# A change to a kernel

A Trainium2 kernel in raw Bass. Each change is traced through the code before it is run; then its result is given, and at the end why.

## The inputs

From the reference program:

~~~python
kernel_name = 'mk_gnn_resnorm_d2_gnn_r8_e627a1'
~~~

The reference program's inputs, by name, type and shape:

~~~text
x: float32 [6250, 64]
src: int32 [206250]
dst: int32 [206250]
edge_attr_64: float32 [206250, 64]
edge_type_4: int32 [206250]
L0_gnn_W1_w: float32 [64, 64]
L0_gnn_W1_b: float32 [64]
L0_gnn_W2_w: float32 [64, 64]
L0_gnn_W2_b: float32 [64]
L0_gnn_W_att_w: float32 [64, 64]
L0_gnn_W_att_b: float32 [64]
L0_gnn_a: float32 [128, 1]
L1_gnn_W_fc: float32 [64, 64]
L1_gnn_W_fcr: float32 [64, 64]
L1_gnn_loop_W: float32 [64, 64]
~~~

## The kernel

This version passes the check below. Parts that the changes do not touch are left out, as marked.

~~~python
import concourse.bass as bass
from concourse import mybir
from contextlib import ExitStack
P = 128
D = 64
N = 6250
E = 206250
TPC = 4
CH = TPC * P
NCH = -(-E // (2 * CH))
HT = NCH * TPC
HALF = HT * P
T = 2 * HT
SPC = 2 * TPC
NT = -(-N // P)
NPAD = NT * P
ACCW = NPAD + P
GT = 7
NG = NT // GT
PAIRS = -(-GT // 2)
XW = D + 2
BIG = float(2.0 ** 100)
NW = 32
META = 12
UNROLL = 8
HEAD = 2 * UNROLL
NZ = 8
BLK = -(-T // P)
AIDED = [k for k in range(2 * NZ - 1, NCH - 2, NZ)]
HW = P // 2
def lagged(m, u, lag):
    d = u - lag
    return m * UNROLL + d, d % 4, m * (UNROLL // 4) + d // 4, d % 2, m * (UNROLL // 2) + d // 2
def ring(m, u, lag):
    d = u - lag
    return d % NZ, m * (UNROLL // NZ) + d // NZ
def live(m, k):
    return not isinstance(m, int) or 0 <= k < NCH
def late(m, count):
    return not isinstance(m, int) or count > 0
def run_steps(eng, lags, step, ahead=0):
    total = NCH + lags
    loops = (NCH - HEAD - ahead) // UNROLL
    for s in range(HEAD):
        step(s // UNROLL, s % UNROLL)
    with eng.Fori(HEAD // UNROLL, HEAD // UNROLL + loops) as m:
        for u in range(UNROLL):
            step(m, u)
    for s in range(HEAD + loops * UNROLL, total):
        step(s // UNROLL, s % UNROLL)
def edge_loads(m, k):
    if not isinstance(m, int):
        return 2
    left = min(max(E - HALF - k * CH, 0), CH)
    return 1 + (left >= P) + (left % P > 0)
def whole_slots(m, k):
    return [s for s in range(SPC) if s % 2 == 0 or not isinstance(m, int) or HALF + k * CH + s // 2 * P < E]
assert HEAD + (NCH - HEAD) // UNROLL * UNROLL <= (E - HALF) // CH
def aided(k):
    return k in AIDED
class Chain:
    def __init__(self, eng, sem, base=0):
        self.eng, self.sem, self.base, self.n = eng, sem, base, 0
    def __call__(self, ins):
        ins.then_inc(self.sem, 1)
        self.n += 1
        self.eng.wait_ge(self.sem, self.base + self.n)
def gnn_kernel(nc, x, src, dst, edge_attr, edge_type, W1, b1, W2, b2, Watt, batt, a, Wfc, Wfcr, loopW, out):
    f32, i32, u32, bf16 = mybir.dt.float32, mybir.dt.int32, mybir.dt.uint32, mybir.dt.bfloat16
    ALU, ACT, AX = mybir.AluOpType, mybir.ActivationFunctionType, mybir.AxisListType
    ds = bass.ds
    xtab = nc.dram_tensor("xtab", (NPAD, XW), f32).ap()
    htab = nc.dram_tensor("htab", (NPAD, D), f32).ap()
    negd = nc.dram_tensor("negd", (2 * HALF,), bf16).ap()
    sdd = nc.dram_tensor("sdd", (NPAD,), f32).ap()
    ctx = ExitStack()
    with ctx:
        def sb(name, shape, dt=f32):
            return ctx.enter_context(nc.sbuf_tensor(name, shape, dt))
        def sem(name):
            return ctx.enter_context(nc.semaphore(name))
# ... lines 82 to 87 left out
        acc = [sb("accA", [P, ACCW]), sb("accB", [P, ACCW])]
        xs = sb("xs", [P, NT, D])
        hh = sb("hh", [P, 2, NT * D])
        hs = hh[:, 0, :].rearrange("p (t c) -> p t c", c=D)
        hl = hh[:, 1, :].rearrange("p (t c) -> p t c", c=D)
        xtb = hh[:, :, :].rearrange("p a b -> p (a b)")[:, 0:NT * XW].rearrange("p (t c) -> p t c", c=XW)
        ident = sb("ident", [P, P])
        pick = sb("pick", [P, 2, P])
        iota = sb("iota", [P, P])
        iota_i = sb("iota_i", [P, P], i32)
        ones = sb("ones", [1, P])
        tiny = sb("tiny", [P, 1])
        zero = sb("zero", [P, 1])
        W1b = sb("W1b", [D + 1, D + 1])
        b2b = sb("b2b", [P, D])
        W2d = sb("W2d", [P, P])
        WHd = sb("WHd", [P, P])
        WLd = sb("WLd", [P, P])
        WRd = sb("WRd", [P, P])
        loopS = sb("loopS", [D, D])
        wl = sb("wl", [D, 8 * D + 1 + 2])
        wW1 = wl[:, 0:D]
        wW2, wWfc, wWfcr = (wl[:, i * D:(i + 2) * D] for i in (1, 3, 5))
        wAtt = wl[:, 7 * D:8 * D + 1]
        wa = wl[:, 8 * D + 1:8 * D + 3]
        bndM = sb("bndM", [P, 2])
        cont = sb("cont", [P, 1], bf16)
        join = sb("join", [P, 8])
        landed = sb("landed", [P, XW])
        src_row = sb("src_row", [1, P], i32)
        zring = sb("zring", [P, NZ * SPC * XW])
        NF = 10560 - 4 * SPC * XW
        arena = sb("arena", [P, NF])
        at = [0]
        def carve(n, dt=f32):
            w = n if dt in (f32, i32, u32) else -(-n // 2)
            ap = arena[:, at[0]:at[0] + w]
            at[0] += w
            assert at[0] <= NF
            return ap if dt == f32 else ap.bitcast(dt)
        relb = sb("relb", [P, SPC])
        z = [zring[:, i * SPC * XW:(i + 1) * SPC * XW] for i in range(NZ)]
        z0 = [t.rearrange("p (s c) -> p s c", c=XW) for t in z]
        z1 = [t[:, 0:SPC * D].rearrange("p (s c) -> p s c", c=D) for t in z]
        neg = [sb(f"neg{i}", [P, CH + 1], bf16) for i in range(4)]
        M = [carve(CH) for _ in range(2)]
# ... lines 134 to 150 left out
        merged = [carve(GT * P) for _ in range(2)]
        edge_more = carve(2 * CH)
        small = [sb(f"small{i}", [P, 5 * GT]) for i in range(2)]
        prodT = sb("prodT", [P, PAIRS * P])
# ... lines 155 to 158 left out
        def carve1(n):
            ap = big[:, at1[0]:at1[0] + n]
            at1[0] += n
            assert at1[0] <= ACCW
            return ap
# ... lines 164 to 167 left out
        Y = carve1(CH)
        V = [carve1(SPC * P).rearrange("p (s c) -> p s c", c=P) for _ in range(2)]
        assert at1[0] <= ACCW
        x1T = big[:, 2 * CH:2 * CH + NG * PAIRS * P]
        at[0] = 0
        reach2 = carve(2 * NCH)[0:1, :].rearrange("p (h k) -> p h k", h=2)
        drow = carve(HT * 2 + 1, i32)
        negs = carve(HT * 2, bf16)
        rows_dst = carve(BLK * P, i32).rearrange("p (b j) -> p b j", j=P)
        rowf = carve(BLK * P).rearrange("p (b j) -> p b j", j=P)
        dT = carve(T)
        rows_src = hh[:, :, :].rearrange("p a b -> p (a b)")[:, NT * XW:NT * XW + BLK * P].bitcast(i32).rearrange(
            "p (b j) -> p b j", j=P)
        XG = 25
        xv = acc[0][:, 0:XG * D].rearrange("p (t c) -> p t c", c=D)
        xvd = big[:, NT * D:2 * NT * D].rearrange("p (t c) -> p t c", c=D)
        vsd = sb("vsd", [P, 2, D + 1])
        v_const = sb("v_const", [P, 2])
        node_sum = sb("node_sum", [P, 2, NT])
        sd_nodes = sb("sd_nodes", [P, NT])
        ps = ctx.enter_context(nc.psum_tensor("ps", [P, 8 * 512], f32))
        def bank(i, a=0, b=512):
            return ps[:, i * 512 + a:i * 512 + b]
# ... lines 191 to 218 left out
        s_sdl = sem("sdst_everywhere")
        s_xpad = sem("x_padding_set")
        s_xtb = sem("xtab_built")
        s_xtd = sem("xtab_stored")
        s_dve = sem("dve_chain")
        layers = []
        both_layers = (
            *(f"neg_loaded_{i}" for i in range(4)), *(f"z_loaded_{i}" for i in range(NZ)),
            "fwd_done", "max_done", "drop_ready", "bnd_done", "fac_product", "fac_ready",
            "onehot_ready", "sum_done", "acc_done", "merged_0", "merged", "n_product", "sum_ready", "rows_done",
            "dve_epi", "centred", "squared", "var_ready", "std_ready", "join_product", "join_done", "join_ready", "join_exp", "rows_low", "rows_high", "rows_kept", "row_list")
        own = (("xn_ready", "prodT", "prodTs", "w2_product", "x1_ready", "x1_kept", "x1T", "x1Ts", "h_product", "hl_product",
                "h_ready", "hl_ready", "h_stored", "layer_done"),
               ("den_out", "share_ready", "mean_ready", "root_ready"))
        for L in range(2):
            layers.append({n: sem(f"{n}{L}") for n in both_layers + own[L]})
        s_sdst_edge = sem("sdst_of_edges")
        s_score = sem("scores_ready")
        s_score_spread = sem("scores_spread")
        s_score_turned = sem("scores_turned")
        s_max_turned = sem("maxima_turned")
        s_exponent = sem("exponents_ready")
        s_exp = sem("exp_ready")
        s_score_part = sem("score_parts_done")
        s_edge_loaded = [sem(f"edge_loaded_{i}") for i in range(4)]
        s_edge_turned = sem("edges_turned")
# ... lines 245 to 251 left out
        s_sum_h_eh = sem("h_plus_eh")
# ... lines 253 to 255 left out
        NCONST = 22
        s_apart = sem("apart")
        def apart(eng):
            eng.sem_inc(s_apart, 1)
        block = ctx.enter_context(nc.Block())
        def v3(t):
            return t.rearrange("p (t c) -> p t c", c=D)
        def spread(t):
            return t.unsqueeze(2).to_broadcast([P, GT, D])
        def chunk_meta(eng, k, count):
            _, got = nc.values_load_multi_w_load_instructions(
                meta[0:1, ds(k * META, count)], engines=[eng.engine], min_val=0, max_val=N,
                skip_runtime_bounds_check_because="dst values, N for padding, or a difference of two")
            return got
        def table(t, k):
            return t[:, ds(k * SPC, SPC)]
        @block.sync
        def _(sp):
            def tiles_of(rows_, arr, done):
                whole = E // P // P * P
                nb, rest = whole // P, E // P - whole
                sp.dma_start(rows_[:, 0:nb, :], arr[0:whole * P].rearrange("(b q j) -> q b j", q=P, j=P)).then_inc(done, 16)
                sp.dma_start(rows_[0:rest, nb, :],
                             arr[whole * P:(whole + rest) * P].rearrange("(q j) -> q j", j=P)).then_inc(done, 16)
                sp.dma_start(rows_[rest:rest + 1, nb, 0:E % P],
                             arr[(whole + rest) * P:E].rearrange("(q j) -> q j", q=1)).then_inc(done, 16)
# ... lines 282 to 292 left out
            for i, lo in enumerate(range(0, NT, XG)):
                hi = min(lo + XG, NT)
                sp.wait_ge(s_xpart, 1 + i)
                sp.wait_ge(s_xtb, 1 + i)
                sp.dma_start(xtab.rearrange("(p t) c -> p t c", p=P)[:, lo:hi, :], xtb[:, lo:hi, :]).then_inc(s_xtd, 16)
            sp.wait_ge(s_const, 4)
            EP = T
# ... lines 300 to 314 left out
            sp.wait_ge(s_xpart, 2)
            sp.dma_start(sdst[:, 0:NPAD], sdd.rearrange("(o n) -> o n", o=1).to_broadcast([P, NPAD])).then_inc(s_sdl, 16)
            sp.wait_ge(s_negs, 1)
            sp.dma_start(negd.rearrange("(p e) -> p e", p=P), negs).then_inc(s_negd, 16)
            sp.wait_ge(s_negd, 16)
            sp.dma_start(cont[:, :], negd[HALF:HALF + 1].rearrange("(a b) -> a b", b=1).to_broadcast([P, 1])).then_inc(s_cont, 16)
            def list_rows(L, i):
                first = HALF + AIDED[0] * CH + 3 * P
                sp.dma_start(src_row[:, :],
                             src[ds(i * (NZ * CH) + first, P)].rearrange("(a e) -> a e", a=1)).then_inc(L["row_list"], 16)
            def fetch_rows(L, tab, w, i):
                sp.wait_ge(L["row_list"], i * 16 + 16)
                for half, done in enumerate(("rows_low", "rows_high")):
                    if not isinstance(i, int):
                        sp.wait_ge(L["rows_kept"], 2 * i + half - 1)
                    apart(sp)
                    for lo in range(half * HW, (half + 1) * HW, 8):
                        _, at_ = nc.values_load_multi_w_load_instructions(
                            src_row[0:1, lo:lo + 8], engines=[sp.engine], min_val=0, max_val=N - 1,
                            skip_runtime_bounds_check_because="src holds node numbers")
                        for p in range(8):
                            sp.dma_start(landed[lo + p:lo + p + 1, 0:w], tab[ds(at_[p], 1), :]).then_inc(L[done], 16)
            def help_gather(L, tab, w):
                list_rows(L, 0)
                fetch_rows(L, tab, w, 0)
                with sp.Fori(1, len(AIDED)) as i:
                    list_rows(L, i)
                    fetch_rows(L, tab, w, i)
            sp.wait_ge(s_xtd, 32)
            help_gather(layers[0], xtab, XW)
            with sp.Fori(0, NG) as g:
                sp.wait_ge(layers[0]["h_ready"], g + 1)
                sp.dma_start(htab[ds(g * (GT * P), GT * P), :].rearrange("(t p) c -> p t c", p=P),
                             hs[:, ds(g * GT, GT), :]).then_inc(layers[0]["h_stored"], 16)
            sp.wait_ge(layers[0]["h_stored"], 16 * NG)
            help_gather(layers[1], htab, D)
            for g in range(NG):
                sp.wait_ge(layers[1]["rows_done"], g + 1)
                full = min(GT, (N - g * GT * P) // P)
                sp.dma_start(out[g * GT * P:(g * GT + full) * P, :].rearrange("(t p) c -> p t c", p=P),
# ... lines 355 to 359 left out
        def _(g):
# ... lines 361 to 367 left out
            g.affine_select(out=ident[:, :], in_=ident[:, :], compare_op=ALU.not_equal, fill=1.0,
                            base=0, pattern=[[-1, P]], channel_multiplier=1).then_inc(s_const, 1)
            g.iota(iota_i[:, :], pattern=[[1, P]], base=0, channel_multiplier=0).then_inc(s_const, 1)
            for t, value in ((ones[:, :], 1.0), (zring.rearrange("p (s c) -> p s c", c=XW)[:, :, D:D + 1], 1.0), (zero[:, :], 0.0), (tiny[:, :], 1e-30), (WRd[:, :], 0.0), (bndM[:, :], -BIG), (neg[0][:, CH:CH + 1], 0.0),
                             (neg[1][:, CH:CH + 1], 0.0), (neg[2][:, CH:CH + 1], 0.0), (neg[3][:, CH:CH + 1], 0.0), (W1b[:, :], 0.0), (xs[:, NT - 1, :], 0.0),
                             (W2d[:, :], 0.0), (WHd[:, :], 0.0), (WLd[:, :], 0.0)):
                g.memset(t, value).then_inc(s_const, 1)
            g.memset(xtb[:, :, D:D + 1], 1.0).then_inc(s_xones, 1)
            def gather(L, first, last, tab, zz, w, freed):
                for k in range(first, last):
                    if k >= NZ:
                        g.wait_ge(freed, k - NZ + 1)
                    for s in whole_slots(k // UNROLL, k)[:SPC - aided(k)]:
                        rows_ = min(E - (HALF + k * CH + s // 2 * P), P) if s % 2 else P
                        g.indirect_dma_start(zz[k % NZ][0:rows_, s, 0:w], None, tab[:, :],
                                             bass.IndirectOffsetOnAxis(ap=srcT[0:rows_, k * SPC + s:k * SPC + s + 1], axis=0)
                                             ).then_inc(L[f"z_loaded_{k % NZ}"], 16)
            g.wait_ge(s_srcT, 1)
            gather(layers[0], 0, NZ, x, z0, D, layers[0]["sum_done"])
            g.wait_ge(s_xtd, 32)
            gather(layers[0], NZ, NCH, xtab, z0, XW, layers[0]["sum_done"])
            def merge(L, t, rows_):
                if t < NG:
                    if t >= 2:
                        g.wait_ge(L["n_product"], t - 1)
                    cols = slice(t * GT * P, (t + 1) * GT * P)
                    g.tensor_tensor(merged[t % 2][0:rows_, :], acc[0][0:rows_, cols], acc[1][0:rows_, cols], ALU.add).then_inc(L["merged"], 1)
            L = layers[0]
            g.wait_ge(s_x, 32)
            g.wait_ge(s_w, 160)
            for t in range(NG):
                g.tensor_tensor(hs[:, t * GT:(t + 1) * GT, :], xs[:, t * GT:(t + 1) * GT, :],
                                b2b[:, :].unsqueeze(1).to_broadcast([P, GT, D]), ALU.add).then_inc(s_root, 1)
            g.wait_ge(L["merged_0"], 1)
            merge(L, 1, D + 1)
            for t in range(NG):
                if t >= 2:
                    g.wait_ge(L["centred"], t - 1)
                g.wait_ge(s_root, t + 1)
                g.wait_ge(L["xn_ready"], t + 1)
                g.tensor_tensor(v3(summed[t % 2]), hs[:, t * GT:(t + 1) * GT, :], v3(share[t % 2]), ALU.add).then_inc(L["sum_ready"], 1)
                merge(L, t + 2, D + 1)
            g.wait_ge(L["h_stored"], 16 * NG)
            gather(layers[1], 0, NCH, htab, z1, D, s_sum_h_eh)
            L = layers[1]
            for t in range(NG + 2):
                q, f = t - 1, t - 2
                if t < NG:
                    g.wait_ge(L["share_ready"], t + 1)
                    cell = v3(prod[t % 2])[:, 0:GT, :]
                    g.tensor_tensor(cell, cell, hl[:, t * GT:(t + 1) * GT, :], ALU.add).then_inc(L["sum_ready"], 1)
                if f >= 0:
                    g.wait_ge(L["root_ready"], f + 1)
                    g.tensor_tensor(hs[:, f * GT:(f + 1) * GT, :], v3(ybuf[f % 2]), spread(small[f % 2][:, 4 * GT:5 * GT]),
                                    ALU.mult).then_inc(L["rows_done"], 1)
                if 0 <= q < NG:
                    g.wait_ge(L["mean_ready"], q + 1)
                    y = v3(ybuf[q % 2])
                    g.tensor_tensor(y, y, spread(small[q % 2][:, GT:2 * GT]), ALU.subtract).then_inc(L["centred"], 1)
        @block.scalar
        def _(act):
# ... lines 429 to 443 left out
            act.dma_start(xs[0:N - full, NT - 1, :], x[full:N, :]).then_inc(s_x, 16)
            act.activation(acc[1][:, :], zero[:, :].to_broadcast([P, ACCW]), ACT.Copy).then_inc(s_clear, 1)
            act.wait_ge(s_xtb, 2)
            act.activation(acc[0][:, :], zero[:, :].to_broadcast([P, ACCW]), ACT.Copy).then_inc(s_clear, 1)
            def exp_fac(L, m, u, lag):
                k, s4, n4, _, _ = lagged(m, u, lag)
                if live(m, k):
                    act.wait_ge(L["fac_product"], k + 1)
                    if late(m, n4):
                        act.wait_ge(L["acc_done"], (k - 3) * SPC)
                    act.activation(fac[:, 2 * s4:2 * s4 + 2], bank(7, 0, 2), ACT.Exp,
                                   scale=-1.0).then_inc(L["fac_ready"], 1)
            def load_flags(L, m, u, lag):
                k, s4, n4, _, _ = lagged(m, u, lag)
                if live(m, k):
                    if late(m, n4):
                        act.wait_ge(L["max_done"], k - 3)
                    for h in range(2):
                        part = negd[ds(h * HALF + k * CH, CH)].rearrange("(a e) -> a e", a=1)
                        act.dma_start(neg[s4][h * D:(h + 1) * D, 0:CH], part.to_broadcast([D, CH])).then_inc(L[f"neg_loaded_{s4}"], 16)
            def load_edges(m, u, lag):
                load_flags(layers[1], m, u, lag)
                k, s4, n4, _, _ = lagged(m, u, lag)
                if live(m, k):
                    if late(m, n4):
                        act.wait_ge(s_edge_turned, k - 3)
                    by_half = ed[s4].rearrange("p (i h c) -> p i h c", i=TPC, h=2)
                    for h in range(2):
                        left = E - HALF - k * CH if h and isinstance(m, int) else CH
                        whole, rest = min(max(left, 0), CH) // P, min(max(left, 0), CH) % P
                        if whole:
                            act.dma_start(by_half[:, 0:whole, h, :], edge_attr[ds(h * HALF + k * CH, whole * P), :].rearrange(
                                "(i p) c -> p i c", p=P)).then_inc(s_edge_loaded[s4], 16)
                        if rest:
                            act.dma_start(by_half[0:rest, whole, h, :], edge_attr[E - rest:E, :]).then_inc(s_edge_loaded[s4], 16)
            def keep_rows(L, m, u, zz, w, freed):
                for lag, half, done in ((-2, 0, "rows_low"), (1, 1, "rows_high")):
                    k, _, _, _, _ = lagged(m, u, lag)
                    if (u - lag) % NZ == NZ - 1 and (not isinstance(m, int) or aided(k)):
                        i = m - 1 if half == 0 else m - 2
                        act.wait_ge(L[done], (i + 1) * (16 * HW))
                        act.wait_ge(freed, k - NZ + 1)
                        act.activation(zz[NZ - 1][half * HW:(half + 1) * HW, SPC - 1, 0:w], landed[half * HW:(half + 1) * HW, 0:w],
                                       ACT.Copy).then_inc(L["rows_kept"], 1)
            def step0(m, u):
                L = layers[0]
                keep_rows(L, m, u, z0, XW, L["sum_done"])
                k, _, _, s2, n2 = lagged(m, u, 4)
                if live(m, k):
                    act.wait_ge(s_exponent, k + 1)
                    if late(m, n2):
                        act.wait_ge(L["onehot_ready"], (k - 1) * SPC)
                    act.activation(pe_[:, s2 * SPC:(s2 + 1) * SPC], pd[:, s2 * SPC:(s2 + 1) * SPC], ACT.Exp).then_inc(s_exp, 1)
                k, s4, _, _, _ = lagged(m, u, 2)
                if live(m, k):
                    act.wait_ge(s_score, k + 1)
                    if late(m, k):
                        act.wait_ge(s_score_turned, k)
                    act.activation(eb.rearrange("p (s c) -> p s c", c=D),
                                   es[:, s4 * SPC:(s4 + 1) * SPC].unsqueeze(2).to_broadcast([P, SPC, D]),
                                   ACT.Copy).then_inc(s_score_spread, 1)
                exp_fac(L, m, u, 3)
                load_flags(L, m, u, 0)
            act.wait_ge(s_tab, 1)
            run_steps(act, 6, step0)
            def join_exp(L):
                act.wait_ge(L["join_ready"], 1)
                act.activation(join[:, 6:8], join[:, 4:6], ACT.Exp).then_inc(L["join_exp"], 1)
            def square_and_root(L, t):
                act.wait_ge(L["centred"], t + 1)
                if t >= 2:
                    act.wait_ge(L["var_ready"], t - 1)
                act.activation(square[t % 2], ybuf[t % 2], ACT.Square).then_inc(L["squared"], 1)
                act.wait_ge(L["var_ready"], t + 1)
                act.activation(small[t % 2][:, 4 * GT:5 * GT], small[t % 2][:, 3 * GT:4 * GT], ACT.Sqrt).then_inc(L["std_ready"], 1)
            L = layers[0]
            join_exp(L)
            for t in range(NG + 2):
                q, r = t - 1, t - 2
                if t < NG:
                    act.wait_ge(L["prodT"], t + 1)
                    if t:
                        act.wait_ge(L["w2_product"], t)
                    act.activation(prodT[:, :], bank(2, 0, PAIRS * P), ACT.Copy).then_inc(L["prodTs"], 1)
                if 0 <= q < NG:
                    square_and_root(L, q)
                if r >= 0:
                    act.wait_ge(L["h_product"], r + 1)
                    act.activation(hs[:, r * GT:(r + 1) * GT, :], v3(bank(6 + r % 2, 0, GT * D)), ACT.Copy).then_inc(L["h_ready"], 1)
                if 0 <= q < NG:
                    act.wait_ge(L["x1T"], q + 1)
                    act.activation(x1T[:, q * PAIRS * P:(q + 1) * PAIRS * P], bank(3, 0, PAIRS * P), ACT.Copy).then_inc(L["x1Ts"], 1)
                    act.activation(xs[:, q * GT:(q + 1) * GT, :], v3(x1b[q % 2])[:, 0:GT, :], ACT.Copy).then_inc(L["x1_kept"], 1)
            for q in range(NG):
                act.wait_ge(L["hl_product"], q + 1)
                act.activation(hl[:, q * GT:(q + 1) * GT, :], v3(bank(6 + (NG + q) % 2, 0, GT * D)), ACT.Copy).then_inc(L["hl_ready"], 1)
            act.wait_ge(L["merged"], NG - 1)
            act.wait_ge(L["merged_0"], 1)
            for t in acc:
                act.activation(t[:, :], zero[:, :].to_broadcast([P, ACCW]), ACT.Copy).then_inc(L["rows_done"], 1)
            def step1(m, u):
                L = layers[1]
                keep_rows(L, m, u, z1, D, s_sum_h_eh)
                k, _, _, s2, n2 = lagged(m, u, 3)
                if live(m, k):
                    act.wait_ge(s_exp_by_edge, k + 1)
                    if late(m, n2):
                        act.wait_ge(L["sum_done"], k - 1)
                    act.activation(V[s2][:, :, D:P], bank(4).rearrange("p (s c) -> p s c", c=D), ACT.Copy).then_inc(s_exp_out, 1)
                k, _, _, s2, n2 = lagged(m, u, 0)
                if live(m, k):
                    act.wait_ge(s_edge_turned, k + 1)
                    if late(m, n2):
                        act.wait_ge(s_eh_by_edge, k - 1)
                    act.activation(edT[s2], bank(0), ACT.Copy).then_inc(s_edge_out, 1)
                k, _, _, s2, n2 = lagged(m, u, 2)
                if live(m, k):
                    act.wait_ge(s_below_max, k + 1)
                    if late(m, n2):
                        act.wait_ge(s_exp_by_edge, k - 1)
                    act.activation(Ex[s2], Xs, ACT.Exp).then_inc(s_exp_turned, 1)
                exp_fac(L, m, u, 2)
                load_edges(m, u, -2)
            act.wait_ge(s_sdst_edge, NCH * SPC)
            load_edges(0, 0, 0)
            load_edges(0, 1, 0)
            run_steps(act, 5, step1, ahead=3)
            L = layers[1]
            join_exp(L)
            for t in range(NG + 2):
                if t < NG:
                    act.wait_ge(L["n_product"], t + 1)
                    if t >= 2:
                        act.wait_ge(L["share_ready"], t - 1)
                    nb = ps[:, t % 2 * 1024:t % 2 * 1024 + GT * P].rearrange("p (t c) -> p t c", c=P)
                    act.activation(v3(share[t % 2]), nb[:, :, D:P], ACT.Identity, bias=tiny[:, :]).then_inc(L["den_out"], 1)
# ... lines 580 to 582 left out
        def _(pe):
            pe.wait_ge(s_const, NCONST)
            def rows_transposed(n):
                pe.wait_ge(s_rowf, n)
                for b in range(BLK):
                    q = min(P, T - b * P)
                    last = pe.transpose(ps[:, b * P:b * P + q], rowf[0:q, b, :], ident[0:q, 0:q])
                last.then_inc(s_rowT, 1)
# ... lines 591 to 608 left out
            def fac_products(L, m, u, lag):
                k, _, _, s2, n2 = lagged(m, u, lag)
                if live(m, k):
                    pe.wait_ge(L["drop_ready"], k + 1)
                    if late(m, k):
                        pe.wait_ge(L["fac_ready"], k)
                    for h in range(2):
                        last = pe.matmul(bank(7, h, h + 1), pick[:, h, :], drop[:, s2:s2 + 1], start=True, stop=True)
                    last.then_inc(L["fac_product"], 1)
# ... lines 618 to 636 left out
            def step0(m, u):
                L = layers[0]
                sums(L, m, u, 5, z0, NZ, D + 1)
                k, _, _, s2, _ = lagged(m, u, 2)
                if live(m, k):
                    pe.wait_ge(s_score_spread, k + 1)
                    if late(m, k - 1):
                        pe.wait_ge(L["max_done"], k - 1)
                    for i in range(TPC):
                        last = pe.matmul(bank(s2, i * P, (i + 1) * P), eb[:, i * P:(i + 1) * P], ident[:, :], start=True, stop=True)
                    last.then_inc(s_score_turned, 1)
                k, _, _, s2, _ = lagged(m, u, 3)
                if live(m, k):
                    pe.wait_ge(L["max_done"], k + 1)
                    if late(m, k):
                        pe.wait_ge(s_exponent, k)
                    for i in range(TPC):
                        last = pe.matmul(bank(2, 2 * i, 2 * i + 2), M[s2][:, i * P:(i + 1) * P],
                                         ident[:, 0:P:D], start=True, stop=True)
                    last.then_inc(s_max_turned, 1)
                fac_products(L, m, u, 3)
            pe.wait_ge(s_tab, 1)
            run_steps(pe, 6, step0)
            def join_products(L):
                pe.wait_ge(L["bnd_done"], NCH)
                pe.wait_ge(L["fac_ready"], NCH)
                pe.matmul(bank(7, 100, 101), pick[:, 0, :], M[(NCH - 1) % 2][:, CH - 1:CH], start=True, stop=True)
                pe.matmul(bank(7, 101, 102), pick[:, 1, :], bndM[:, (NCH - 1) % 2:(NCH - 1) % 2 + 1], start=True, stop=True).then_inc(L["join_product"], 1)
            L = layers[0]
            join_products(L)
            def wait_merged(L, t):
                if t:
                    pe.wait_ge(L["merged"], t)
                else:
                    pe.wait_ge(L["merged_0"], 1)
            def n_products(t):
                wait_merged(L, t)
                if t >= 2:
                    pe.wait_ge(L["xn_ready"], t - 1)
                for i in range(GT):
                    last = pe.matmul(bank(t % 2, i * (D + 1), (i + 1) * (D + 1)), merged[t % 2][0:D + 1, i * P:(i + 1) * P], W1b[:, :],
                                     start=True, stop=True)
                last.then_inc(L["n_product"], 1)
            def x1_products(q, use, weights, done):
                for i in range(PAIRS):
                    last = pe.matmul(bank(6 + use % 2, i * P, (i + 1) * P), x1T[:, (q * PAIRS + i) * P:(q * PAIRS + i + 1) * P],
                                     weights[:, :], start=True, stop=True)
                last.then_inc(L[done], 1)
# ... lines 685 to 722 left out
            def step1(m, u):
                L = layers[1]
                k, _, _, _, _ = lagged(m, u, 4)
                if live(m, k):
                    pe.wait_ge(s_values, k + 1)
                    pe.wait_ge(s_exp_out, k + 1)
                sums(L, m, u, 4, V, 2, P)
                k, _, _, s2, _ = lagged(m, u, 3)
                if live(m, k):
                    pe.wait_ge(s_exp_turned, k + 1)
                    if late(m, k):
                        pe.wait_ge(s_exp_out, k)
                        pe.wait_ge(s_values, k)
                    for i in range(TPC):
                        last = pe.transpose(bank(4, i * P, (i + 1) * P), Ex[s2][:, i * P:(i + 1) * P], ident[:, :])
                    last.then_inc(s_exp_by_edge, 1)
                k, s4, n4, _, _ = lagged(m, u, 0)
                if live(m, k):
                    pe.wait_ge(s_edge_loaded[s4], n4 * 32 + 16 * edge_loads(m, k))
                    if late(m, k):
                        pe.wait_ge(s_edge_out, k)
                    for i in range(TPC):
                        last = pe.transpose(bank(0, i * P, (i + 1) * P), ed[s4][:, i * P:(i + 1) * P], ident[:, :])
                    last.then_inc(s_edge_turned, 1)
                k, _, _, s2, n2 = lagged(m, u, 1)
                if live(m, k):
                    pe.wait_ge(s_edge_out, k + 1)
                    if late(m, k):
                        pe.wait_ge(s_below_max, k)
                    pe.matmul(bank(1), WRd[:, :], edT[s2], start=True, stop=True).then_inc(s_eh_turned, 1)
                fac_products(L, m, u, 2)
                k, _, _, s2, _ = lagged(m, u, 2)
                if live(m, k):
                    if late(m, k):
                        pe.wait_ge(s_sum_h_eh, k)
                    for i in range(TPC):
                        last = pe.matmul(bank(2, i * P, (i + 1) * P), edT[s2][:, i * P:(i + 1) * P], WRd[:, :], start=True, stop=True)
                    last.then_inc(s_eh_by_edge, 1)
            pe.wait_ge(layers[0]["layer_done"], 1)
            run_steps(pe, 5, step1)
            L = layers[1]
# ... lines 764 to 774 left out
        def _(dve):
# ... lines 776 to 791 left out
            def halves(t):
                return [t.rearrange("p (t h) -> p h t", h=2)[:, h, :] for h in range(2)]
# ... lines 794 to 849 left out
            for h in range(2):
                last = dve.tensor_scalar(halves(biasT)[h], ps[:, h * HT:(h + 1) * HT], 0.0, 0.625, ALU.is_equal, ALU.mult)
            chain(last)
            dve.wait_ge(s_sdl, 16)
            dve.wait_ge(s_clear, 2)
            dve.wait_ge(s_negd, 16)
            dve.sem_inc(s_tab, 1)
            dve.wait_ge(s_cont, 16)
            def rows_landed(L, m, k, z8, n8):
                if z8 < NZ - 1:
                    dve.wait_ge(L[f"z_loaded_{z8}"], n8 * (16 * SPC) + 16 * len(whole_slots(m, k)))
                else:
                    dve.wait_ge(L[f"z_loaded_{z8}"], n8 * (16 * (SPC - 1)) + 16 * SPC)
                    if late(m, n8):
                        dve.wait_ge(L["rows_kept"], 2 * n8)
            def scans(L, m, u, lag, scores, forward):
                k, s4, n4, s2, n2 = lagged(m, u, lag)
                dve.wait_ge(L[f"neg_loaded_{s4}"], (n4 + 1) * 32)
                prev = -BIG if isinstance(k, int) and k == 0 else M[1 - s2][:, CH - 1:CH]
                if late(m, k - 1):
                    dve.wait_ge(L["bnd_done"], k)
                dve.tensor_tensor_scan(forward, neg[s4][:, 0:CH], scores, prev, ALU.add, ALU.max).then_inc(L["fwd_done"], 1)
                dve.wait_ge(L["fwd_done"], k + 1)
                dve.tensor_tensor_scan(M[s2][:, ::-1], neg[s4][:, CH:0:-1], forward[:, ::-1], -BIG,
                                       ALU.add, ALU.max).then_inc(L["max_done"], 1)
                dve.wait_ge(L["max_done"], k + 1)
                if late(m, n2):
                    dve.wait_ge(L["fac_product"], k - 1)
                if isinstance(k, int) and k == 0:
                    dve.memset(drop[:, 0:1], 0.0).then_inc(L["drop_ready"], 1)
                else:
                    dve.tensor_scalar(drop[:, s2:s2 + 1], M[s2][:, 0:1], prev, 0.0, ALU.subtract, ALU.max).then_inc(L["drop_ready"], 1)
                dve.scalar_tensor_tensor(bndM[:, s2:s2 + 1], M[s2][:, 0:1], bnd[:, ds(k, 1)], bndM[:, 1 - s2:2 - s2],
                                         ALU.add, ALU.max).then_inc(L["bnd_done"], 1)
            def add_windows(L, m, u, lag, rows_):
                k, s4, _, _, _ = lagged(m, u, lag)
                if not live(m, k):
                    return
                dve.wait_ge(L["sum_done"], k + 1)
                dve.wait_ge(L["fac_ready"], k + 1)
                apart(dve)
                reach, *first = chunk_meta(dve, k, 3)
                if L is layers[1] and isinstance(k, int) and k == 0:
                    dve.wait_ge(layers[0]["rows_done"], 2)
                with dve.If(reach < NW):
                    if late(m, k):
                        dve.wait_ge(L["acc_done"], k * SPC)
                    for h in range(2):
                        win = acc[h][0:rows_, ds(first[h], NW)]
                        dve.scalar_tensor_tensor(win, win, fac[0:rows_, 2 * s4 + h:2 * s4 + h + 1], bank(5 + h, 0, NW)[0:rows_, :],
                                                 ALU.mult, ALU.add).then_inc(L["acc_done"], TPC)
                with dve.Else():
                    at_ = chunk_meta(dve, k, 1 + SPC)[1:]
                    for s in range(SPC):
# ... lines 904 to 906 left out
                        if not (isinstance(k, int) and k == 0 and s < 2):
                            dve.wait_ge(L["acc_done"], k * SPC + s - 1)
                        if s < 2:
                            dve.scalar_tensor_tensor(win, win, fac[0:rows_, 2 * s4 + h:2 * s4 + h + 1], new,
                                                     ALU.mult, ALU.add).then_inc(L["acc_done"], 1)
                        else:
                            dve.tensor_tensor(win, win, new, ALU.add).then_inc(L["acc_done"], 1)
            def step0(m, u):
                L = layers[0]
# ... lines 916 to 996 left out
                dve.sem_inc(L["join_ready"], 1)
# ... lines 998 to 1003 left out
                dve.sem_inc(L["join_done"], 1)
# ... lines 1005 to 1008 left out
            def mean(L, chain, t):
                sm = small[t % 2][:, GT:2 * GT]
                chain(dve.tensor_reduce(sm, v3(ybuf[t % 2]), AX.X, ALU.add))
                return dve.tensor_scalar(sm, sm, 1.0 / D, None, ALU.mult)
            def centre(L, chain, t):
                chain(mean(L, chain, t))
                y = v3(ybuf[t % 2])
                dve.tensor_tensor(y, y, spread(small[t % 2][:, GT:2 * GT]), ALU.subtract).then_inc(L["centred"], 1)
            def variance(L, chain, t):
                sm = small[t % 2]
                dve.wait_ge(L["squared"], t + 1)
                chain(dve.tensor_reduce(sm[:, 2 * GT:3 * GT], v3(square[t % 2]), AX.X, ALU.add))
                dve.tensor_scalar(sm[:, 3 * GT:4 * GT], sm[:, 2 * GT:3 * GT], 1.0 / D, 1e-5, ALU.mult, ALU.add).then_inc(L["var_ready"], 1)
            def reciprocal_root(L, t):
                root = small[t % 2][:, 4 * GT:5 * GT]
                dve.wait_ge(L["std_ready"], t + 1)
                return dve.reciprocal(root, root)
            def scale(L, chain, t, dest):
                chain(reciprocal_root(L, t))
                return dve.tensor_tensor(dest, v3(ybuf[t % 2]), spread(small[t % 2][:, 4 * GT:5 * GT]), ALU.mult)
            dve.wait_ge(s_x, 32)
            L = layers[0]
# ... lines 1031 to 1072 left out
            def step1(m, u):
                L = layers[1]
                add_windows(L, m, u, 5, P)
                k, _, _, s2, _ = lagged(m, u, 2)
                if live(m, k):
                    dve.wait_ge(s_eh_turned, k + 1)
                    scans(L, m, u, 2, bank(1), bank(3))
                    if late(m, k):
                        dve.wait_ge(s_exp_turned, k)
                    dve.tensor_tensor(Xs, bank(1), M[s2], ALU.subtract).then_inc(s_below_max, 1)
                k, _, _, s2, n2 = lagged(m, u, 3)
                z8, n8 = ring(m, u, 3)
                if live(m, k):
                    if late(m, n2):
                        dve.wait_ge(L["sum_done"], k - 1)
                    apart(dve)
                    reach, = chunk_meta(dve, k, 1)
                    with dve.If(reach < NW):
                        dve.tensor_tensor(oh[s2][:, :, 0:NW], iota[:, 0:NW].unsqueeze(1).to_broadcast([P, SPC, NW]),
                                          table(relC, k).unsqueeze(2).to_broadcast([P, SPC, NW]), ALU.is_equal
                                          ).then_inc(L["onehot_ready"], SPC)
                    with dve.Else():
                        for s in range(SPC):
                            dve.tensor_scalar(oh[s2][:, s, :], iota[:, :], relT[:, ds(k * SPC + s, 1)], None,
                                              ALU.is_equal).then_inc(L["onehot_ready"], 1)
                    rows_landed(L, m, k, z8, n8)
                    dve.wait_ge(s_eh_by_edge, k + 1)
                    if late(m, k):
                        dve.wait_ge(s_values, k)
                    dve.tensor_tensor(Y, bank(2), z[z8][:, 0:SPC * D], ALU.add).then_inc(s_sum_h_eh, 1)
                    dve.wait_ge(s_exp_out, k + 1)
                    dve.wait_ge(s_sum_h_eh, k + 1)
                    dve.tensor_tensor(V[s2][:, :, 0:D], bank(4).rearrange("p (s c) -> p s c", c=D), Y.rearrange("p (s c) -> p s c", c=D),
                                      ALU.mult).then_inc(s_values, 1)
            run_steps(dve, 5, step1)
            L = layers[1]
# ... lines 1109 to 1130 left out
_INS = ['x', 'src', 'dst', 'edge_attr_64', 'edge_type_4', 'L0_gnn_W1_w', 'L0_gnn_W1_b', 'L0_gnn_W2_w', 'L0_gnn_W2_b',
        'L0_gnn_W_att_w', 'L0_gnn_W_att_b', 'L0_gnn_a', 'L1_gnn_W_fc', 'L1_gnn_W_fcr', 'L1_gnn_loop_W']
_OUTS = [((N, D), 'float32')]
def kernel(**inputs):
# ... lines 1135 to 1140 left out
    for name in _INS:
        a = _np.ascontiguousarray(inputs[name])
        arrays[f"in_{name}_dram"] = a
        args.append(nc.dram_tensor(f"in_{name}_dram", a.shape, _mybir.dt.from_np(a.dtype), kind="ExternalInput").ap())
    for i, (shape, dtype) in enumerate(_OUTS):
        dt = _mybir.dt.from_np(_np.dtype(dtype))
        args.append(nc.dram_tensor(f"out_{i}_dram", shape, dt, kind="ExternalOutput").ap())
# ... lines 1148 to 1152 left out
~~~

## The check

Each version is built for the chip and then run in the instruction-level simulator with its race detector on. The run must end, and the outputs must be finite and agree with the reference within bounds. A version can fail by a data race, a semaphore race, a deadlock, NaN or inf, wrong values, a read of memory that it has not written, or a refusal by the build. The simulator fills memory that was never written with NaN and refuses most reads of bytes that still belong to an earlier tile.

## Change 1, to the kernel above

~~~diff
--- before.py
+++ after.py
@@ -28,6 +28,8 @@
 BLK = -(-T // P)
 AIDED = [k for k in range(2 * NZ - 1, NCH - 2, NZ)]
 HW = P // 2
+SHARED = [k for k in range(NZ + 3, NCH - 2, NZ)]
+QR = HW // NZ
 def lagged(m, u, lag):
     d = u - lag
     return m * UNROLL + d, d % 4, m * (UNROLL // 4) + d // 4, d % 2, m * (UNROLL // 2) + d // 2
@@ -94,7 +96,6 @@
         ident = sb("ident", [P, P])
         pick = sb("pick", [P, 2, P])
         iota = sb("iota", [P, P])
-        iota_i = sb("iota_i", [P, P], i32)
         ones = sb("ones", [1, P])
         tiny = sb("tiny", [P, 1])
         zero = sb("zero", [P, 1])
@@ -115,6 +116,8 @@
         join = sb("join", [P, 8])
         landed = sb("landed", [P, XW])
         src_row = sb("src_row", [1, P], i32)
+        landed_half = sb("landed_half", [P, XW])
+        src_half = sb("src_half", [1, HW], i32)
         zring = sb("zring", [P, NZ * SPC * XW])
         NF = 10560 - 4 * SPC * XW
         arena = sb("arena", [P, NF])
@@ -176,6 +179,7 @@
         rows_dst = carve(BLK * P, i32).rearrange("p (b j) -> p b j", j=P)
         rowf = carve(BLK * P).rearrange("p (b j) -> p b j", j=P)
         dT = carve(T)
+        iota_i = carve(P, i32)
         rows_src = hh[:, :, :].rearrange("p a b -> p (a b)")[:, NT * XW:NT * XW + BLK * P].bitcast(i32).rearrange(
             "p (b j) -> p b j", j=P)
         XG = 25
@@ -225,13 +229,19 @@
         both_layers = (
             *(f"neg_loaded_{i}" for i in range(4)), *(f"z_loaded_{i}" for i in range(NZ)),
             "fwd_done", "max_done", "drop_ready", "bnd_done", "fac_product", "fac_ready",
-            "onehot_ready", "sum_done", "acc_done", "merged_0", "merged", "n_product", "sum_ready", "rows_done",
-            "dve_epi", "centred", "squared", "var_ready", "std_ready", "join_product", "join_done", "join_ready", "join_exp", "rows_low", "rows_high", "rows_kept", "row_list")
-        own = (("xn_ready", "prodT", "prodTs", "w2_product", "x1_ready", "x1_kept", "x1T", "x1Ts", "h_product", "hl_product",
+            "onehot_ready", "sum_done", "acc_done", "n_product", "sum_ready", "rows_done",
+            "dve_epi", "centred", "squared", "var_ready", "std_ready", "join_product", "join_done", "join_ready", "join_exp", "rows_low", "rows_high", "half_rows")
+        own = (("merged_0", "merged", "xn_ready", "prodT", "prodTs", "w2_product", "x1_ready", "x1_kept", "x1T", "x1Ts", "h_product", "hl_product",
                 "h_ready", "hl_ready", "h_stored", "layer_done"),
                ("den_out", "share_ready", "mean_ready", "root_ready"))
         for L in range(2):
             layers.append({n: sem(f"{n}{L}") for n in both_layers + own[L]})
+            layers[L]["aided_so_far"] = L * len(AIDED)
+            layers[L]["shared_so_far"] = L * len(SHARED)
+        s_rows_kept = sem("rows_kept")
+        s_row_list = sem("row_list")
+        s_half_kept = sem("half_kept")
+        s_half_list = sem("half_list")
         s_sdst_edge = sem("sdst_of_edges")
         s_score = sem("scores_ready")
         s_score_spread = sem("scores_spread")
@@ -321,12 +331,12 @@
             def list_rows(L, i):
                 first = HALF + AIDED[0] * CH + 3 * P
                 sp.dma_start(src_row[:, :],
-                             src[ds(i * (NZ * CH) + first, P)].rearrange("(a e) -> a e", a=1)).then_inc(L["row_list"], 16)
+                             src[ds(i * (NZ * CH) + first, P)].rearrange("(a e) -> a e", a=1)).then_inc(s_row_list, 16)
             def fetch_rows(L, tab, w, i):
-                sp.wait_ge(L["row_list"], i * 16 + 16)
+                sp.wait_ge(s_row_list, (L["aided_so_far"] + i) * 16 + 16)
                 for half, done in enumerate(("rows_low", "rows_high")):
                     if not isinstance(i, int):
-                        sp.wait_ge(L["rows_kept"], 2 * i + half - 1)
+                        sp.wait_ge(s_rows_kept, 2 * (L["aided_so_far"] + i) + half - 1)
                     apart(sp)
                     for lo in range(half * HW, (half + 1) * HW, 8):
                         _, at_ = nc.values_load_multi_w_load_instructions(
@@ -378,7 +388,7 @@
                     if k >= NZ:
                         g.wait_ge(freed, k - NZ + 1)
                     for s in whole_slots(k // UNROLL, k)[:SPC - aided(k)]:
-                        rows_ = min(E - (HALF + k * CH + s // 2 * P), P) if s % 2 else P
+                        rows_ = min(E - (HALF + k * CH + s // 2 * P), P) if s % 2 else HW if s == SPC - 2 and k in SHARED else P
                         g.indirect_dma_start(zz[k % NZ][0:rows_, s, 0:w], None, tab[:, :],
                                              bass.IndirectOffsetOnAxis(ap=srcT[0:rows_, k * SPC + s:k * SPC + s + 1], axis=0)
                                              ).then_inc(L[f"z_loaded_{k % NZ}"], 16)
@@ -484,10 +494,37 @@
                         act.wait_ge(L[done], (i + 1) * (16 * HW))
                         act.wait_ge(freed, k - NZ + 1)
                         act.activation(zz[NZ - 1][half * HW:(half + 1) * HW, SPC - 1, 0:w], landed[half * HW:(half + 1) * HW, 0:w],
-                                       ACT.Copy).then_inc(L["rows_kept"], 1)
+                                       ACT.Copy).then_inc(s_rows_kept, 1)
+            def list_half(L, k):
+                act.dma_start(src_half[:, :], src[ds(k * CH + 3 * P + HW, HW)].rearrange("(a e) -> a e", a=1)).then_inc(s_half_list, 16)
+            def keep_half(L, m, u, zz, w, freed):
+                k, _, _, _, _ = lagged(m, u, 1)
+                if (u - 1) % NZ == 3 and (not isinstance(m, int) or k in SHARED):
+                    act.wait_ge(L["half_rows"], m * (16 * HW))
+                    act.wait_ge(freed, k - NZ + 1)
+                    act.activation(zz[3][HW:P, SPC - 2, 0:w], landed_half[HW:P, 0:w], ACT.Copy).then_inc(s_half_kept, 1)
+            def fetch_half(L, m, u, tab, w):
+                j = (u - 4) % NZ
+                k, _, _, _, _ = lagged(m, u, j - 7)
+                if not isinstance(m, int) or k in SHARED:
+                    i = m if u >= 4 else m - 1
+                    if j == 0:
+                        act.wait_ge(s_half_list, (L["shared_so_far"] + i) * 16 + 16)
+                        if late(m, i):
+                            act.wait_ge(s_half_kept, L["shared_so_far"] + i)
+                    apart(act)
+                    _, at_ = nc.values_load_multi_w_load_instructions(
+                        src_half[0:1, j * QR:(j + 1) * QR], engines=[act.engine], min_val=0, max_val=N - 1,
+                        skip_runtime_bounds_check_because="src holds node numbers")
+                    for p in range(QR):
+                        row = HW + j * QR + p
+                        act.dma_start(landed_half[row:row + 1, 0:w], tab[ds(at_[p], 1), :]).then_inc(L["half_rows"], 16)
+                    if j == NZ - 1 and (not isinstance(m, int) or k + NZ in SHARED):
+                        list_half(L, k + NZ)
             def step0(m, u):
                 L = layers[0]
                 keep_rows(L, m, u, z0, XW, L["sum_done"])
+                keep_half(L, m, u, z0, XW, L["sum_done"])
                 k, _, _, s2, n2 = lagged(m, u, 4)
                 if live(m, k):
                     act.wait_ge(s_exponent, k + 1)
@@ -504,7 +541,10 @@
                                    ACT.Copy).then_inc(s_score_spread, 1)
                 exp_fac(L, m, u, 3)
                 load_flags(L, m, u, 0)
+                fetch_half(L, m, u, xtab, XW)
             act.wait_ge(s_tab, 1)
+            act.wait_ge(s_xtd, 32)
+            list_half(layers[0], SHARED[0])
             run_steps(act, 6, step0)
             def join_exp(L):
                 act.wait_ge(L["join_ready"], 1)
@@ -544,6 +584,7 @@
             def step1(m, u):
                 L = layers[1]
                 keep_rows(L, m, u, z1, D, s_sum_h_eh)
+                keep_half(L, m, u, z1, D, s_sum_h_eh)
                 k, _, _, s2, n2 = lagged(m, u, 3)
                 if live(m, k):
                     act.wait_ge(s_exp_by_edge, k + 1)
@@ -564,7 +605,10 @@
                     act.activation(Ex[s2], Xs, ACT.Exp).then_inc(s_exp_turned, 1)
                 exp_fac(L, m, u, 2)
                 load_edges(m, u, -2)
+                fetch_half(L, m, u, htab, D)
             act.wait_ge(s_sdst_edge, NCH * SPC)
+            act.wait_ge(layers[0]["h_stored"], 16 * NG)
+            list_half(layers[1], SHARED[0])
             load_edges(0, 0, 0)
             load_edges(0, 1, 0)
             run_steps(act, 5, step1, ahead=3)
@@ -856,12 +900,14 @@
             dve.sem_inc(s_tab, 1)
             dve.wait_ge(s_cont, 16)
             def rows_landed(L, m, k, z8, n8):
+                if z8 == 3 and late(m, n8):
+                    dve.wait_ge(s_half_kept, L["shared_so_far"] + n8)
                 if z8 < NZ - 1:
                     dve.wait_ge(L[f"z_loaded_{z8}"], n8 * (16 * SPC) + 16 * len(whole_slots(m, k)))
                 else:
                     dve.wait_ge(L[f"z_loaded_{z8}"], n8 * (16 * (SPC - 1)) + 16 * SPC)
                     if late(m, n8):
-                        dve.wait_ge(L["rows_kept"], 2 * n8)
+                        dve.wait_ge(s_rows_kept, 2 * (L["aided_so_far"] + n8))
             def scans(L, m, u, lag, scores, forward):
                 k, s4, n4, s2, n2 = lagged(m, u, lag)
                 dve.wait_ge(L[f"neg_loaded_{s4}"], (n4 + 1) * 32)
~~~

### Trace

1. The diff by hunk:
   - It adds `SHARED` and `QR`.
   - It moves `iota_i` from its own tensor into the setup arena.
   - It adds `landed_half` and `src_half`.
   - It makes `merged`/`merged_0` layer-0 only.
   - It replaces the per-layer `rows_kept`/`row_list` by shared `s_rows_kept`/`s_row_list` with base `aided_so_far`.
   - It adds per-layer `half_rows` and shared `s_half_kept`, `s_half_list` with base `shared_so_far`.
   - `gather` fetches only 64 rows of slot 6 for k in `SHARED`.
   - ACT gains `list_half`, `keep_half`, `fetch_half` and their calls, plus waits on `s_xtd` and `h_stored`.
   - `rows_landed` waits on the new counters.

2. Constants. NCH = ceil(206250/1024) = 202, HT = 808, HALF = 103424, T = 1616, BLK = 13. AIDED is 15, 23, ..., 199, which is 24 entries. SHARED is 11, 19, ..., 195, also 24 entries. QR = 8.

3. Does the moved `iota_i` fit? The setup carve is 404 + 1617 + 808 + 1664 + 1664 + 1616 = 7773 words, and with 128 more it is 7901. NF is 10560 - 2112 = 8448, so the assert holds. `g.iota(iota_i...)` still writes it under the same name. The line that reads it is left out. The sizes of the SBUF tensors grow by 264 + 256 - 512 = 8 bytes, which is negligible.

4. Semaphore count. Removed are 2 + 2 for `row_list`/`rows_kept` and 1 + 1 for `merged`/`merged_0` of layer 1. Added are two `half_rows` and four shared ones. The net is zero. Printed users of `merged` all use `layers[0]`.

5. Shared AIDED counters. SP lists once statically and 23 times in `Fori(1, 24)`, which is 24 per layer. Layer 1 waits for `(24 + i) * 16 + 16`, which its own list i completes. ACT makes 48 kept copies in layer 0: the last low one at m=24, u=5 (k=199) and the last high one in the tail at m=25, u=0. DVE waits for `2 * (24 + n8)` in layer 1. These bases agree.

6. `gather` and `keep_half`. Slot 6 is even, so it is half 0, tile 3. Its missing rows 64..127 are edges `k*CH + 3P + HW` onward, matching `list_half`. The Pool DMA still adds 16, so `z_loaded_3` keeps its count. `keep_half` fires at u=4 with k = 8m+3. For k=11, m=1 and it waits `half_rows >= 1024`, which is 64 DMAs of 16. `freed >= k-7` guards the ring slot. DVE at k=11 has n8=1 and waits `s_half_kept >= 1`. At k=195 it waits 24. The partitions 64..127 match on both sides of the copy. These close.

7. `fetch_half` by hand. For u=4..7, j = 0..3 and k = 8m+11. For u=0..3, j = 4..7 and k = 8m+3. In the static head at m=0, u=4, k=11 and i=0: it waits `s_half_list >= 16`, supplied by `list_half(layers[0], SHARED[0])`. At m=1, u=0..3, k=11 and i=0 for quarters 4..7, and j=7 lists k=19. At m=1, u=4, i=1: it waits list 32 and `s_half_kept >= 1`, which `keep_half` of the same step has just issued. So the first trips are right.

8. Does the dynamic loop stop at the last shared chunk? In layer 0, `run_steps(act, 6, step0)` has loops = (202 - 16)//8 = 23, so m runs 2..24. The guard is `not isinstance(m, int) or k in SHARED`, so inside the loop it is always true. At m=24, u=3: k=195, j=7, and `list_half(L, 203)` is issued, although 203 is not in SHARED. At m=24, u=4..7: k=203 and i=24. ACT waits `s_half_list >= 400` and then fetches 32 rows for chunk 203. The tail at m=25 is static, k=203 is refused, and quarters 4..7 never run. The address 203*512 + 448 = 104384 lies inside src, so nothing is out of bounds.

9. What does that leave? Layer 0 has issued 1 + 24 = 25 lists, so `s_half_list` stands at 400. Layer 1 assumes `shared_so_far` = 24. Its first `list_half` is the 26th and brings the value to 416. At layer 1's m=0, u=4, ACT does `act.wait_ge(s_half_list, (24 + 0) * 16 + 16)`, that is 400, which is already met. This wait therefore does not hold the register loads from `src_half[0:1, 0:8]` until the DMA that writes `src_half` has landed. The waits in between concern flags, edges and other engines; none is on this DMA's own semaphore. Issue from the same ACT queue is no order: the Trainium skill's DMA page says only the full completion increment shows that the data has landed. For every later i, too, the wait is one list short.

10. The surplus fetch has a second effect. The 32 DMAs for k=203 write `landed_half` rows 64..95 and add 512 to layer 0's `half_rows`, but no line waits for that excess. The last wait is `m * 1024` = 24576 at m=24, issued before them. Layer 1's first quarters write the same rows from `htab`, with no wait on `s_half_kept` since `late(0, 0)` is false. Two DMAs through one queue are not ordered by that queue, per the same page.

11. Does layer 1 itself overrun? `ahead=3` gives loops = 183//8 = 22, m = 2..23, and the tail starts at s=192. At m=23, u=4..7, k=195; the static tail m=24 finishes it and refuses 203. Only layer 0 runs over, so the base for layer 1 is what goes wrong.

12. Could something fail earlier? The ACT wait on `s_xtd` is fed by SP after `s_xtb`, and ACT issues its clears before it. `h_stored` depends on `h_ready`, which ACT has already signalled. No cycle shows. Layer 0's own waits are exact until the surplus. Stale indices are still possible node numbers, so wrong values would be a consequence. Overlapping increments on `s_half_list` are a secondary matter. Likely first met are the accesses to `src_half` and `landed_half` at the start of layer 1, which no wait on `s_half_list` or `half_rows` orders there. The forecast is a data race.

Verdict before the run: it fails with a data race (chance of passing: 4 in 100).

### Result

The version failed with a semaphore race.

~~~text
SemaphoreRace: Activation (I-16322) waits for semaphore $227 half_list >= 416, which can be met by Activation (I-15643) (incremented it to 416) and also by Activation (I-16298) (incremented it to 432): on hardware the wait may pass after either.
~~~

## Trying a fix

Steps 8 and 9 found this: the surplus list for chunk 203 makes 400, so layer 1's first list reaches 416 and its second 432. The reported wait is `i` = 1, issued after both, and nothing awaited 416 in between. Layer 0's loop must stop one trip earlier.

~~~diff
--- before.py
+++ after.py
@@ -546,5 +546,5 @@
             act.wait_ge(s_xtd, 32)
             list_half(layers[0], SHARED[0])
-            run_steps(act, 6, step0)
+            run_steps(act, 6, step0, ahead=3)
             def join_exp(L):
                 act.wait_ge(L["join_ready"], 1)
~~~

The loop now runs m = 2 to 23 and steps 192 to 207 are static, where 203 is refused for both list and fetch. Layer 0 then makes 24 lists, 384, and layer 1's first reaches the awaited 400. The surplus writes to `landed_half` vanish too. `keep_rows` and `keep_half` keep their counts in the static tail. The remaining risk is a fault further into layer 1, or in left-out lines such as the reader of the moved `iota_i`. Chance of passing: 85 in 100.

The patched version passed the check.

The run confirms the one-line repair; the patched version was not run on a chip. It cures the fault: layer 0 ends after 24 lists, so every layer-1 wait counts its own list. No order is added and all of the change stays; eight steps move from the loop into the static tail. Setting layer 1's `shared_so_far` to 25 would not do: the waits on `s_half_kept` use the same base, and layer 0 makes only 24 of those copies. At m=1, u=4 of layer 1, ACT would wait for 26 when it has issued only 25, and the next copy comes later in its own stream. The surplus fetch would stay as well.

## Why change 1 failed

For a wait for at least a count that equal DMA increments raise, as on `s_half_list`, an uncounted increment is safe only when it is ordered after the wait or after the increments that the wait counted. Here the later list was issued before the wait, with no wait on the earlier one between them, so it is ordered after neither.

Before the change the layer-0 loop had no list to issue for a chunk beyond the last, and the SP lists for the aided rows came from `sp.Fori(1, len(AIDED))`, which stops exactly.

A chip could be harmed: the wait can pass on the previous list, and by the Trainium skill's DMA page only the full increment shows that data has landed, so `src_half` may be read stale (not run).

The trace in hindsight. Steps 8 and 9 reached the cause. Step 12 misranked it with "Overlapping increments on `s_half_list` are a secondary matter". Step 9 put numbers only on the first layer-1 wait, which layer 0 had already met, and never on the next, at m=1, u=4, just after `list_half(L, k + NZ)` at u=3.

The claim that unordered accesses are met first, and with it the forecast of a data race, was not borne out: the run reported no race on `src_half` or `landed_half` before this. Why not is not shown.

Step 10's surplus fetch, 32 DMAs whose increments of layer 0's `half_rows` no line waits for, is a real hole by the code, though the run does not report it. The patched version lacks it: no fetch for 203, and layer 0's last wait of 24576 covers all 24 × 1024.

To carry over. When a semaphore is shared across two passes with a fixed base, count the increments the dynamic loop really issues, its unguarded last trip included, then check for each wait of the second pass that every increment it does not count is ordered after the wait or after the increments that it counts.
